# A change to a kernel

A Trainium2 kernel in raw Bass. Each change is traced through the code before it is run; then its result is given, and at the end why.

## The inputs

From the reference program:

~~~python
kernel_name = 'mk_seq_preln_d1_jaxref_r2_0b256b'
~~~

The reference program's inputs, by name, type and shape:

~~~text
L0_attn_x: float32 [8, 2048, 512]
L0_attn_A_log: float32 [512, 16]
L0_attn_D: float32 [512]
L0_attn_x_proj_w: float32 [96, 512]
L0_attn_dt_proj_w: float32 [512, 64]
L0_attn_dt_proj_b: float32 [512]
L0_ffn_weight_q: int8 [512, 512]
L0_ffn_weight_scale: float32 [512]
L0_ffn_bias: float32 [512]
~~~

## The kernel

This version passes the check below. Parts that the changes do not touch are left out, as marked.

~~~python
import concourse.bass as bass
from concourse import mybir
from contextlib import ExitStack
PERIOD = 1000
PLACES = {
        "act_b": (-254, -225, -223, -180, -180, -169, -139, -106, -105, -62, -29, 24, 33, 33, 72, 72, 108,
        108, 146, 157, 241, 241, 241, 241, 252, 361, 367, 382, 382, 385, 401, 518, 554, 554, 554, 555, 564,
        565, 582, 590, 675, 700),
        "add_b": (1370,),
        "add_c": (2141,),
        "aggr0": (-1134,),
        "amax": (1155,),
        "ascale": (1263,),
        "b_c": (-452,),
        "bc_out": (-478,),
        "bias_p": (20000, 20001, 20002, 20003),
        "carry": (32, 51, 110, 154, 208, 294, 329, 354, 528, 560, 594, 645, 663, 754, 829, 932),
        "centre": (1370, 1370, 1371, 1380),
        "d_t": (-442, -407, -375, -369),
        "decay": (-186, -185, -149, -113, -61, -58, -33, -7, -6, 30, 37, 37, 37, 37, 62, 62, 62, 109, 129,
        139, 142, 142, 142, 142, 180, 197, 197, 197, 222, 222, 222, 280, 280, 284, 299, 303, 347, 347, 414,
        470, 472, 509, 515, 515, 520, 530, 530, 537, 600, 633, 635, 635, 662, 662, 662, 662, 662, 662, 662,
# ... lines 23 to 79 left out
FIRST = {
# ... lines 81 to 152 left out
LAST = {
# ... lines 154 to 196 left out
def build(nc, cs, dg, b4, x, a_log, d_skip, wxp, wdt, dt_b, wq, ws, bias, out):
# ... lines 198 to 202 left out
    ALU = mybir.AluOpType
    ACT = mybir.ActivationFunctionType
    B, LB, D, NS = x.shape[0], 2048, 512, 16
    L = 512
    T = L // 128
    KB = D // 128
    NCH = B * LB // L
    CPB = LB // L
    END = NCH - 1
    MAGIC = 12582912.0
    NX = 4
    ROWS = {2: 4, 5: 4, 8: 4, 11: 4, 14: 4, 15: 2}
    DIAG = tuple(ROWS)
    SCALED = tuple(n for n in range(NS) if ROWS.get(n, 0) < T)
    BYACT = tuple((n, j) for n in SCALED for j in range(ROWS.get(n, 0), T))
    NPB = 3
    NXP = 1
    NXA = T - NXP
    NB, NDG = len(SCALED), len(DIAG)
    W = NDG * T * 128
    NA, ND, NG, NR = 7, 3, 2, 4
    xf = x.rearrange("b l d -> (b l) d")
    of = out.rearrange("b l d -> (b l) d")
    AX = mybir.AxisListType
    ctx = ExitStack()
    with ctx:
        def sb(name, shape, dt=fp32):
            return ctx.enter_context(nc.sbuf_tensor(name, shape, dt))
        def ps(name, shape, dt=fp32):
            return ctx.enter_context(nc.psum_tensor(name, shape, dt))
        def sem(name):
            return ctx.enter_context(nc.semaphore(name))
        X = [sb(f"X{i}", [128, T, D]) for i in range(NX)]
        XN = [sb(f"XN{i}", [128, T, D]) for i in range(2)]
        DEL = [sb(f"DEL{i}", [128, KB, L]) for i in range(2)]
        CB = sb("CB", [128, 4 * NG, L])
        XT = sb("XT", [128, KB, L])
        XP = sb("XP", [97, L])
        BC = [sb(f"BC{i}", [128, T, NS]) for i in range(2)]
        A = [sb(f"A{i}", [128, KB, L]) for i in range(NA)]
        DB = [sb(f"DB{i}", [128, T, D]) for i in range(ND)]
        DG = sb("DG", [128, NR, T, 128])
        CAR = sb("CAR", [128, NS, KB])
        C = sb("C", [128, T, D])
        QT = sb("QT", [128, T, KB, 128], bf16)
        ST = sb("ST", [128, T, 6])
        MV = sb("MV", [128, T, 2])
        SX = sb("SX", [128, 3, T])
        SM = sb("SM", [128, 4, T])
        PW = sb("PW", [128, 4, T])
        RO = sb("RO", [128, 4, T])
        AM = sb("AM", [128, 4, T])
        ones = sb("ones", [128, 128])
        eps = sb("eps", [128, 2])
        idf = sb("idf", [128, 128])
        wqb = sb("wqb", [128, KB, D], bf16)
        wxs = sb("wxs", [128, KB, 96])
        wds = sb("wds", [97, D])
        al = sb("al", [128, KB, NS])
        ae = sb("ae", [128, KB, NS])
        an = sb("an", [128, KB, NS])
        dd = sb("dd", [128, KB, 128])
        dks = sb("dks", [128, KB])
        wsb = sb("wsb", [128, D])
        bib = sb("bib", [128, D])
        one = sb("one", [1, 128], bf16)
        big = sb("big", [1, D], bf16)
        CQ = C[:, 0:T // 2, :].rearrange("p t d -> p (t d)").bitcast(int16)
        CT = C[:, T // 2:T, :].rearrange("p t d -> p (t d)").bitcast(int16).rearrange("p (b r) -> p b r", r=128)
        PB = [ps(f"PB{i}", [128, L]) for i in range(NPB)]
        Y = [ps(f"Y{i}", [128, D]) for i in range(T)]
        PM = ps("PM", [128, 512])
        s_w = sem("s_w")
        s_w2 = sem("s_w2")
        s_w3 = sem("s_w3")
        s_xl = [sem(f"s_xl{i}") for i in range(NX)]
        s_x0 = [sem(f"s_x0{j}") for j in range(T)]
        s_id = sem("s_id")
        s_one = sem("s_one")
        s_zero = sem("s_zero")
        s_zd = [sem(f"s_zd{i}") for i in range(2)]
        s_ae = sem("s_ae")
        s_an = sem("s_an")
        s_wb = sem("s_wb")
        s_db = sem("s_db")
        s_car = sem("s_car")
        s_mul = sem("s_mul")
        s_mg = sem("s_mg")
        s_cs = sem("s_cs")
        s_cb = [sem(f"s_cb{i}") for i in range(NG)]
        s_dgs = sem("s_dgs")
        s_dgl = [sem(f"s_dgl{i}") for i in range(NR)]
        s_dd = sem("s_dd")
        s_dy = sem("s_dy")
        s_y = sem("s_y")
        s_exp = sem("s_exp")
        s_tb = sem("s_tb")
        s_th = sem("s_th")
        s_scan = sem("s_scan")
        s_bn = sem("s_bn")
        s_ag = sem("s_ag")
        s_nm = sem("s_nm")
        s_sq = sem("s_sq")
        s_rs = sem("s_rs")
        s_sh = sem("s_sh")
        s_lv = sem("s_lv")
        s_st = sem("s_st")
        s_xn = sem("s_xn")
        s_xnp = sem("s_xnp")
        s_xt = sem("s_xt")
        s_xe = sem("s_xe")
        s_xd = sem("s_xd")
        s_xp = sem("s_xp")
        s_xpe = sem("s_xpe")
        s_bct = sem("s_bct")
        s_bce = sem("s_bce")
        s_dt = sem("s_dt")
        s_del = sem("s_del")
        s_dlt = sem("s_dlt")
        s_du = sem("s_du")
        s_c = sem("s_c")
        s_cl = sem("s_cl")
        s_am = sem("s_am")
        s_la = sem("s_la")
        s_ro = sem("s_ro")
        s_ir = sem("s_ir")
        s_qu = sem("s_qu")
        s_as = sem("s_as")
        s_k = sem("s_k")
        s_pv = sem("s_pv")
        s_z = sem("s_z")
        s_zm = sem("s_zm")
        s_ep = sem("s_ep")
        s_big = sem("s_big")
        s_qt = sem("s_qt")
        s_tr = sem("s_tr")
        s_qe = sem("s_qe")
        s_mm = sem("s_mm")
        s_o = sem("s_o")
        s_xb = sem("s_xb")
        s_fp = sem("s_fp")
        s_fv = sem("s_fv")
        s_end = sem("s_end")
        s_oa = sem("s_oa")
        s_op = sem("s_op")
        s_b4 = sem("s_b4")
        s_xo = [sem(f"s_xo{i}") for i in range(2)]
        s_ab = [sem(f"s_ab{i}") for i in range(2)]
        s_ac = [sem(f"s_ac{i}") for i in range(2)]
        block = ctx.enter_context(nc.Block())
        def bank(p, i):
            return PM if p else Y[i]
        def bank_q(p, j):
            return PM if p < END else Y[j]
        def place(name, i, p):
            if p == 0 and i < len(FIRST.get(name, ())):
                return FIRST[name][i]
            if p == END and name in LAST:
                return PERIOD * p + LAST[name][i]
            return PERIOD * p + PLACES[name][i]
        def run(**tasks):
            for _, name, i, p in sorted((place(name, i, p), name, i, p) for name in tasks
                                        for i in range(len(PLACES[name])) for p in range(NCH)):
                tasks[name](p, i)
        def car_done(s):
            full, k = divmod(s + 1, NS)
            return (full - full // CPB) * NS + (k if full % CPB != CPB - 1 else 0)
        def scaled(s):
            full, k = divmod(s + 1, NS)
            return full * NB + len([n for n in SCALED if n < k])
        def loaded(p):
            return 16 * (p // NX + (1 if p % NX else 0))
        def rows(p):
            return XN[(p + 1) % 2] if p == END else C
        def diag_unit(e):
            return NS * (e // NDG) + DIAG[e % NDG]
        def scaled_unit(m):
            return NS * (m // NB) + SCALED[m % NB]
        @block.sync
        def _(sp):
            def load(p):
                i = p % NX
                if p >= NX:
                    sp.wait_ge(s_xo[(p - NX) % 2], 16 * ((p - NX) // 2 + 1))
                    sp.wait_ge(s_c, T * (p - NX + 1))
                sp.dma_start(X[i][:, :, :], xf[p * L:(p + 1) * L, :].rearrange("(t p) d -> p t d", p=128))\
                  .then_inc(s_xl[i], 16)
            def later(p):
                if p >= 2:
                    load(p)
            def store_c(p):
                sp.wait_ge(s_xpe, p + 1)
                if p >= 2:
                    for q in range(4 * p - 4 - NG, 4 * p - 4):
                        sp.wait_ge(s_cb[q % NG], 16 * (q // NG + 1))
                sp.dma_start(cs[p % 2], XP[80:96, :]).then_inc(s_cs, 16)
            def load_c(p, q):
                sp.wait_ge(s_cs, 16 * (p + 1))
                i = 4 * p + q
                if i >= NG:
                    sp.wait_ge(s_mul, 4 * (i - NG) + 4)
                sp.dma_start(CB[:, 4 * (i % NG):4 * (i % NG) + 4, :],
                             cs[p % 2, 4 * q:4 * q + 4, :].partition_broadcast(128)).then_inc(s_cb[i % NG], 16)
            def store_g(p):
                sp.wait_ge(s_bce, p + 1)
                if p <= 1:
                    sp.wait_ge(s_zd[p], 16)
                if p >= 2:
                    for e in range(NDG * (p - 2), NDG * (p - 1)):
                        sp.wait_ge(s_dgl[e % NR], 16 * (e // NR + 1))
                diagonals = dg[p % 2, 0:128 * (W + 1)].rearrange("(p w) -> p w", w=W + 1)[:, 0:W]\
                    .rearrange("p (n j c) -> p n j c", n=NDG, c=128)
                for d, n in enumerate(DIAG):
                    sp.dma_start(diagonals[:, d, :, 0], BC[p % 2][:, :, n], allow_slow_non_contiguous=True)\
                      .then_inc(s_dgs, 16)
            def load_g(p, d):
                e = NDG * p + d
                sp.wait_ge(s_dgs, 16 * NDG * (p + 1))
                if e >= NR:
                    sp.wait_ge(s_tb, 4 * diag_unit(e - NR) + 4)
                elif e == NR - 1:
                    sp.wait_ge(s_zd[1], 16)
                sp.dma_start(DG[:, e % NR, :, :],
                             dg[p % 2, 0:128 * W].rearrange("(p n j c) -> p n j c", p=128, n=NDG, c=128)[:, d, :, :])\
                  .then_inc(s_dgl[e % NR], 16)
            def put_x(p):
                if p == END:
                    return
                sp.wait_ge(s_y, T * (p + 1))
                sp.dma_start(of[p * L:(p + 1) * L, :].rearrange("(t p) d -> p t d", p=128), X[p % NX][:, :, :])\
                  .then_inc(s_xo[p % 2], 16)
            def turn(p):
                if p == END:
                    return
                sp.wait_ge(s_c, T * (p + 1))
                sp.dma_start_transpose(CT, CQ).then_inc(s_tr, 16)
            def blank(i, r):
                sp.dma_start(dg[i, 0:128 * W].rearrange("(p n w) -> p n w", p=128, n=NDG),
                             DG[:, r, :, :].rearrange("p j c -> p (j c)").unsqueeze(1).broadcast_to([128, NDG, T * 128]))\
                  .then_inc(s_zd[i], 16)
# ... lines 443 to 452 left out
            def late(p, i):
                if p:
                    return
                if i == 1:
                    blank(1, NR - 1)
# ... lines 458 to 467 left out
            def put_last(p, j):
                if p == END:
                    sp.wait_ge(s_fp if j < 2 else s_fv, j % 2 + 1)
                    sp.dma_start(of[p * L + j * 128:p * L + (j + 1) * 128, :], rows(p)[:, j, :]).then_inc(s_end, 16)
            run(put_last=put_last, late=late, turn=lambda p, i: turn(p), load=lambda p, i: later(p), store_c=lambda p, i: store_c(p), load_c=load_c,
                store_g=lambda p, i: store_g(p), load_g=load_g, put_x=lambda p, i: put_x(p))
# ... lines 474 to 480 left out
        def _(gp):
# ... lines 482 to 493 left out
            gp.wait_ge(s_one, 1)
            gp.affine_select(out=idf[:, :], in_=ones[:, :], compare_op=ALU.is_equal, fill=0.0,
                             base=0, pattern=[[-1, 128]], channel_multiplier=1).then_inc(s_id, 1)
            def shift0(p):
                gp.wait_ge(s_rs, p + 1)
                if p >= 1:
                    gp.wait_ge(s_xn, NXA * p)
                gp.tensor_tensor(SM[:, 3, :], SM[:, 2, :], SM[:, 1, :], ALU.mult).then_inc(s_sh, 1)
            def xn_p(p, i):
                j = NXA + i
                if i == 0:
                    gp.wait_ge(s_sh, p + 1)
                    if p >= 2:
                        gp.wait_ge(s_tb, 4 * NS * (p - 1))
                gp.tensor_scalar(XN[p % 2][:, j, :], X[p % NX][:, j, :], SM[:, 2, j:j + 1], SM[:, 3, j:j + 1],
                                 ALU.mult, ALU.add).then_inc(s_xnp, 1)
                if p == 0 and i == NXP - 1:
                    skip()
            def skip():
                gp.wait_ge(s_ae, 1)
                gp.tensor_scalar(an[:, :, :], ae[:, :, :], -1.0, 1.0, ALU.mult, ALU.mult).then_inc(s_an, 1)
                gp.wait_ge(s_id, 1)
                gp.wait_ge(s_w, 80)
                for g in range(KB):
                    gp.tensor_scalar(dd[:, g, :], idf[:, :], dks[:, g:g + 1], 1.0, ALU.mult, ALU.mult).then_inc(s_dd, 1)
            def ascale(p):
                if p >= 1:
                    gp.wait_ge(s_st, p)
                gp.wait_ge(s_ir, p + 1)
                gp.tensor_tensor(PW[:, 3, :], PW[:, 1, :], RO[:, 3, :], ALU.mult).then_inc(s_qu, 1)
                gp.wait_ge(s_qu, p + 1)
                gp.tensor_tensor(RO[:, 1, :], PW[:, 3, :], RO[:, 2, :], ALU.add).then_inc(s_as, 1)
                gp.wait_ge(s_as, p + 1)
                gp.wait_ge(s_pv, p + 1)
                gp.tensor_tensor(AM[:, 0, :], RO[:, 0, :], RO[:, 1, :], ALU.mult).then_inc(s_z, 1)
                gp.wait_ge(s_z, p + 1)
                if p >= 1:
                    gp.wait_ge(s_oa, T * p)
                gp.tensor_scalar(AM[:, 1, :], AM[:, 0, :], 2e-6 * D, 1.0 / (254.0 * D), ALU.max, ALU.mult).then_inc(s_zm, 1)
            def step(p):
                if p == END:
                    gp.wait_ge(s_st, p)
                gp.wait_ge(s_k, p + 1)
                gp.tensor_tensor(AM[:, 3, :], AM[:, 2, :], RO[:, 0, :], ALU.mult).then_inc(s_st, 1)
            def times_c(k, n):
                s = NS * k + n
                if s == NS * NCH - 1:
                    gp.wait_ge(s_cb[s // 4 % NG], 16 * (s // 4 // NG + 1))
                    for g in range(KB):
                        gp.wait_ge(s_scan, 4 * s + g + 1)
                        gp.tensor_tensor(A[s % NA][:, g, :], A[s % NA][:, g, :], CB[:, s % (4 * NG), :],
                                         ALU.mult).then_inc(s_mg, 1)
                    return
                if k % CPB != CPB - 1:
                    gp.wait_ge(s_car, car_done(s))
                else:
                    gp.wait_ge(s_scan, 4 * (s + 1))
                gp.wait_ge(s_cb[s // 4 % NG], 16 * (s // 4 // NG + 1))
                gp.tensor_tensor(A[s % NA][:, :, :], A[s % NA][:, :, :],
                                 CB[:, s % (4 * NG), :].unsqueeze(1).broadcast_to([128, KB, L]), ALU.mult).then_inc(s_mul, 1)
            def centre(p, j):
                if p == END:
                    return
                if j == 0:
                    gp.wait_ge(s_st, p + 1)
                    gp.wait_ge(s_nm, p + 1)
                gp.tensor_scalar(CQ[:, j * D:(j + 1) * D], X[p % NX][:, j, :], SX[:, 1, j:j + 1], AM[:, 3, j:j + 1],
                                 ALU.add, ALU.mult).then_inc(s_c, 1)
            def scale_p(p):
                if p == END:
                    return
                gp.wait_ge(s_oa, T * (p + 1))
                gp.wait_ge(s_w3, 32)
                gp.tensor_tensor(C[:, :, :], C[:, :, :], wsb[:, :].unsqueeze(1).broadcast_to([128, T, D]), ALU.mult)\
                  .then_inc(s_op, 1)
            def add_b(p):
                if p == END:
                    return
                if p == 0:
                    gp.wait_ge(s_b4, 16)
                gp.wait_ge(s_xo[p % 2], 16 * (p // 2 + 1))
                gp.dma_start(of[p * L:(p + 1) * L, :].rearrange("(p t) d -> p (t d)", p=128),
                             b4.rearrange("t d -> (t d)").partition_broadcast(128), accum_op=ALU.add).then_inc(s_ab[p % 2], 16)
            def add_c(p):
                if p == END:
                    return
                gp.wait_ge(s_op, p + 1)
                gp.wait_ge(s_ab[p % 2], 16 * (p // 2 + 1))
                gp.dma_start(of[p * L:(p + 1) * L, :].rearrange("(t p) d -> p t d", p=128), C[:, :, :],
                             accum_op=ALU.add).then_inc(s_ac[p % 2], 16)
            def bias_p(p, j):
                if p == END:
                    gp.wait_ge(s_cl, T)
                    gp.wait_ge(s_w3, 32)
                    gp.tensor_tensor(X[p % NX][:, j, :], X[p % NX][:, j, :], bib[:, :], ALU.add).then_inc(s_xb, 1)
            def last_p(p, j):
                if p == END:
                    gp.wait_ge(s_o, j + 1)
                    gp.wait_ge(s_xb, j + 1)
                    gp.tensor_tensor(rows(p)[:, j, :], rows(p)[:, j, :], X[p % NX][:, j, :], ALU.add).then_inc(s_fp, 1)
            run(bias_p=bias_p, last_p=last_p, shift0=lambda p, i: shift0(p), xn_p=xn_p, ascale=lambda p, i: ascale(p), step=lambda p, i: step(p), centre=centre,
                times_c=times_c, scale_p=lambda p, i: scale_p(p), add_b=lambda p, i: add_b(p), add_c=lambda p, i: add_c(p))
        @block.scalar
        def _(act):
            act.preload_act_table_set("natural_log_exp_and_others")
            def decay(k, i):
                n, g = divmod(i, KB)
                s = NS * k + n
                if n == 0:
                    act.wait_ge(s_del, KB * k + g + 1)
                    if k == 0:
                        act.wait_ge(s_an, 1)
                if g == 0 and s >= NA:
                    act.wait_ge(s_th, 4 * (s - NA + 1))
                act.activation(A[s % NA][:, g, :], DEL[k % 2][:, g, :], ACT.Exp, scale=an[:, g, n:n + 1])\
                   .then_inc(s_exp, 1)
            def carry(k, n):
                s = NS * k + n
                if k % CPB != CPB - 1:
                    act.wait_ge(s_scan, 4 * (s + 1))
                    act.activation(CAR[:, n, :], A[s % NA][:, :, L - 1], ACT.Copy).then_inc(s_car, 1)
            def act_b(k, i):
                n, j = BYACT[i]
# ... lines 617 to 621 left out
                if j == ROWS.get(n, 0):
                    if m >= ND:
                        act.wait_ge(s_tb, 4 * scaled_unit(m - ND) + 4)
                i = act.activation(DB[m % ND][:, j, :], XN[k % 2][:, j, :], ACT.Copy, scale=BC[k % 2][:, j, n:n + 1])
                if j == T - 1:
                    i.then_inc(s_db, 1)
            def log0(p):
                act.wait_ge(s_ag, T * (p + 1))
                if p == 0:
                    act.wait_ge(s_one, 3)
                else:
                    act.wait_ge(s_sh, p)
                act.activation(SM[:, 0, :], MV[:, :, 1], ACT.Ln, bias=eps[:, 0:1]).then_inc(s_ep, 1)
                act.activation(SM[:, 1, :], MV[:, :, 0], ACT.Copy, scale=-1.0).then_inc(s_ep, 1)
            def rstd0(p):
                act.wait_ge(s_ep, 2 * p + 2)
                if p >= 1:
                    act.wait_ge(s_xn, NXA * p)
                    act.wait_ge(s_xnp, NXP * p)
                act.activation(SM[:, 2, :], SM[:, 0, :], ACT.Exp, scale=-0.5).then_inc(s_rs, 1)
            def square(p, j):
                act.wait_ge(s_y, T * p + j + 1)
                if j == 0:
                    act.wait_ge(s_wb, 2)
                    if p == END:
                        act.wait_ge(s_tb, 4 * NS * p)
                    elif p >= 1:
                        act.wait_ge(s_ac[(p - 1) % 2], 16 * ((p - 1) // 2 + 1))
                        act.wait_ge(s_pv, p)
                act.activation(rows(p)[:, j, :], X[p % NX][:, j, :], ACT.Square, bias=SX[:, 0, j:j + 1], scale=-float(D),
                               accum_out=SX[:, 2, j:j + 1]).then_inc(s_sq, 1)
            def var1(p):
                act.wait_ge(s_sq, T * (p + 1))
                if p >= 1:
                    act.wait_ge(s_c, T * p)
                    act.wait_ge(s_st, p)
                act.activation(PW[:, 0, :], SX[:, 2, :], ACT.Ln, bias=eps[:, 0:1], scale=1.0 / D ** 3).then_inc(s_lv, 1)
                act.activation(SX[:, 1, :], SX[:, 0, :], ACT.Copy, scale=-1.0 / D).then_inc(s_nm, 1)
                act.wait_ge(s_lv, p + 1)
                act.activation(RO[:, 0, :], PW[:, 0, :], ACT.Exp, scale=-0.5).then_inc(s_pv, 1)
            def root(p):
                act.wait_ge(s_am, p + (T if p == END else 1))
                if p >= 1:
                    act.wait_ge(s_as, p)
                act.activation(PW[:, 2, :], PW[:, 1, :], ACT.Ln, bias=eps[:, 1:2]).then_inc(s_la, 1)
                act.wait_ge(s_la, p + 1)
                act.activation(RO[:, 2, :], PW[:, 2, :], ACT.Exp, scale=0.5).then_inc(s_ro, 1)
            def xn(p, j):
                if j == 0:
                    act.wait_ge(s_sh, p + 1)
                    if p >= 2:
                        act.wait_ge(s_tb, 4 * NS * (p - 1))
                act.activation(XN[p % 2][:, j, :], X[p % NX][:, j, :], ACT.Identity, bias=SM[:, 3, j:j + 1],
                               scale=SM[:, 2, j:j + 1]).then_inc(s_xn, 1)
                if p == 0 and j == NXA - 1:
                    act.wait_ge(s_w, 80)
                    act.activation(ae[:, :, :], al[:, :, :], ACT.Exp).then_inc(s_ae, 1)
            def xt_out(p, g):
                n = KB * p + g
                if p > 0 or g % 2 == 0:
                    act.wait_ge(s_xt, n + 1)
                    if g == 0 and p >= 1:
                        act.wait_ge(s_dy, T * p)
                    act.activation(XT[:, g, :], bank(p, g)[:, :], ACT.Copy).then_inc(s_xe, 1)
                if p == 0 and g == KB - 1:
                    act.preload_act_table_set("softplus")
            def xp_out(p):
                act.wait_ge(s_xp, p + 1)
                if p >= 1:
                    act.wait_ge(s_dt, KB * p)
                    act.wait_ge(s_cs, 16 * p)
                act.activation(XP[0:96, :], PM[0:96, :], ACT.Copy).then_inc(s_xpe, 1)
            def bc_out(p):
                act.wait_ge(s_bct, p + 1)
                if p >= 2:
                    act.wait_ge(s_dgs, 16 * NDG * (p - 1))
                act.activation(BC[p % 2][:, :, :], PM[:, :].rearrange("p (t e) -> p t e", t=T)[:, :, 64:80],
                               ACT.Copy).then_inc(s_bce, 1)
            def delta(p, g):
                act.wait_ge(s_dt, KB * p + g + 1)
                if g == 0 and p >= 2:
                    act.wait_ge(s_exp, 4 * NS * (p - 1))
                    act.wait_ge(s_dlt, T * (p - 1))
                act.activation(DEL[p % 2][:, g, :], bank(p, g)[:, :], ACT.Softplus).then_inc(s_del, 1)
                if g == KB - 1:
                    act.preload_act_table_set("natural_log_exp_and_others")
            def scale_a(p, j):
                if p == END:
                    return
                act.wait_ge(s_mm, T * p + j + 1)
                act.wait_ge(s_k, p + 1)
                act.activation(C[:, j, :], bank_q(p, j)[:, :], ACT.Copy, scale=AM[:, 1, j:j + 1]).then_inc(s_oa, 1)
            def qt_out(p, j):
                if p == END:
                    act.wait_ge(s_qt, j + 1)
                    if j == 0:
                        act.wait_ge(s_mm, T * p)
                    act.activation(QT[:, j, :, :].rearrange("p k l -> p (k l)"), Y[j][:, :], ACT.Copy,
                                   bias=-MAGIC).then_inc(s_qe, 1)
                elif j == 0:
                    act.wait_ge(s_tr, 16 * (p + 1))
                    if p >= 1:
                        act.wait_ge(s_mm, T * p)
                    act.activation(QT[:, :, :, :].rearrange("p t k l -> p (t k l)"), CT.rearrange("p b r -> p (b r)"), ACT.Copy)\
                       .then_inc(s_qe, 1)
            run(xn=xn, square=square, log0=lambda p, i: log0(p), rstd0=lambda p, i: rstd0(p), var1=lambda p, i: var1(p), root=lambda p, i: root(p),
                xt_out=xt_out, delta=delta,
                xp_out=lambda p, i: xp_out(p), bc_out=lambda p, i: bc_out(p),
                qt_out=qt_out, scale_a=scale_a, decay=decay, act_b=act_b,
                carry=carry)
        @block.tensor
        def _(pe):
            pe.wait_ge(s_id, 1)
            for i in range(40):
                pe.transpose(PM[:, 0:128], idf[:, :], idf[:, :])
            def tb(k, i):
                n, g = divmod(i, KB)
                s = NS * k + n
                if g == 0:
                    if n in DIAG:
                        pe.wait_ge(s_du, T * (k + 1))
                        e = NDG * k + DIAG.index(n)
                        pe.wait_ge(s_dgl[e % NR], 16 * (e // NR + 1))
                    if n in SCALED:
                        pe.wait_ge(s_db, scaled(s))
                u = 4 * s + g
                if u >= NPB:
                    pe.wait_ge(s_scan, u - NPB + 1)
                for j in range(T):
                    if j < ROWS.get(n, 0):
                        i = pe.matmul(PB[u % NPB][:, j * 128:(j + 1) * 128], XN[k % 2][:, j, g * 128:(g + 1) * 128],
                                      DG[:, (NDG * k + DIAG.index(n)) % NR, j, :], start=True, stop=True)
                    else:
                        i = pe.transpose(PB[u % NPB][:, j * 128:(j + 1) * 128],
                                         DB[(scaled(s) - 1) % ND][:, j, g * 128:(g + 1) * 128], idf[:, :])
                i.then_inc(s_tb, 1)
            def th(k, i):
                n, j = divmod(i, T)
                s = NS * k + n
                if j == 0:
                    if s == NS * NCH - 1:
                        pe.wait_ge(s_mg, KB)
                    else:
                        pe.wait_ge(s_mul, s + 1)
                if n == 0:
                    if k >= 1:
                        pe.wait_ge(s_y, T * (k - 1) + j + 1)
                    else:
                        pe.wait_ge(s_dd, KB)
                    for g in range(KB):
                        i = pe.matmul(Y[j][:, g * 128:(g + 1) * 128], XT[:, g, j * 128:(j + 1) * 128], dd[:, g, :],
                                      start=(g == 0), stop=False, skip_group_check=True)
                    i.then_inc(s_dy, 1)
                for g in range(KB):
                    i = pe.matmul(Y[j][:, g * 128:(g + 1) * 128], A[s % NA][:, g, j * 128:(j + 1) * 128], idf[:, :],
                                  is_transpose=True, start=False, stop=(n == NS - 1), skip_group_check=True)
                i.then_inc(s_th, 1)
            def idle(p, i):
                if p == END:
                    if i == 0:
                        pe.wait_ge(s_y, T * NCH)
                        pe.wait_ge(s_oa, T * END)
                    elif i == 1:
                        pe.wait_ge(s_sq, T * NCH)
                    elif i == 2:
                        pe.wait_ge(s_as, NCH)
                    else:
                        pe.wait_ge(s_k, NCH)
                    for _ in range((16, 22, 12, 6)[i]):
                        pe.transpose(PM[:, 0:128], idf[:, :], idf[:, :])
            def warm(p, i):
                if p == 0:
                    if i == 0:
                        pe.wait_ge(s_bce, 1)
                    for _ in range(8):
                        pe.transpose(PM[:, 0:128], idf[:, :], idf[:, :])
            def x_t(p, g):
                if g == 0:
                    pe.wait_ge(s_xn, NXA * (p + 1))
                    pe.wait_ge(s_xnp, NXP * (p + 1))
                    if p >= 1:
                        pe.wait_ge(s_du, T * p)
                    if p >= 3:
                        pe.wait_ge(s_oa, T * (p - 2))
                elif p:
                    pe.wait_ge(s_xe, KB * p + g - 2)
                for j in range(T):
                    i = pe.transpose(bank(p, g)[:, j * 128:(j + 1) * 128], XN[p % 2][:, j, g * 128:(g + 1) * 128],
                                     idf[:, :])
                i.then_inc(s_xt, 1)
            def x_p(p, g):
                if p == 0:
                    pe.wait_ge(s_xd if g % 2 else s_xe, g // 2 + 1)
                    pe.wait_ge(s_w, 80)
                elif g == 0:
                    pe.wait_ge(s_xe, KB * (p + 1) - 2)
                i = pe.matmul(PM[0:96, :], wxs[:, g, :], XT[:, g, :], start=(g == 0), stop=(g == KB - 1))
                if g == KB - 1:
                    i.then_inc(s_xp, 1)
            def b_c(p):
                pe.wait_ge(s_xpe, p + 1)
                for j in range(T):
                    i = pe.transpose(PM[:, j * 128:j * 128 + 96], XP[0:96, j * 128:(j + 1) * 128], idf[0:96, 0:96])
                i.then_inc(s_bct, 1)
            def d_t(p, g):
                if g == 0:
                    if p == 0:
                        pe.wait_ge(s_xpe, 1)
                        pe.wait_ge(s_one, 5)
                    else:
                        pe.wait_ge(s_bce, p + 1)
                elif p:
                    pe.wait_ge(s_del, KB * p + g)
                pe.matmul(bank(p, g)[:, :], wds[:, g * 128:(g + 1) * 128], XP[:, :], start=True, stop=True)\
                  .then_inc(s_dt, 1)
            def dl_t(p, j):
                if j == 0:
                    pe.wait_ge(s_del, KB * (p + 1))
                elif p:
                    pe.wait_ge(s_du, T * p + j)
                for g in range(KB):
                    i = pe.transpose(bank(p, j)[:, g * 128:(g + 1) * 128], DEL[p % 2][:, g, j * 128:(j + 1) * 128],
                                     idf[:, :])
                i.then_inc(s_dlt, 1)
            def q_t(p, j):
                if p < END:
                    return
                pe.wait_ge(s_cl, j + 1)
                if j == 0:
                    pe.wait_ge(s_big, 2)
                    pe.wait_ge(s_du, T * NCH)
                    pe.wait_ge(s_oa, T * p)
                pe.matmul(Y[j][:, :], one[:, :], big[:, :], start=True, stop=False, skip_group_check=True)
                for g in range(KB):
                    i = pe.matmul(Y[j][:, g * 128:(g + 1) * 128], rows(p)[:, j, g * 128:(g + 1) * 128], idf[:, :],
                                  is_transpose=True, start=False, stop=(g == KB - 1), skip_group_check=True)
                i.then_inc(s_qt, 1)
            def q_mm(p, j):
                n = T * p + j
                if p == END:
                    pe.wait_ge(s_qe, p + j + 1)
                elif j == 0:
                    pe.wait_ge(s_qe, p + 1)
                    pe.wait_ge(s_du, T * min(p + 3, NCH))
                    if p >= 1:
                        pe.wait_ge(s_oa, T * p)
                else:
                    pe.wait_ge(s_oa, n)
                if n == 0:
                    pe.wait_ge(s_wb, 2)
                for g in range(KB):
                    i = pe.matmul(bank_q(p, j)[:, :], QT[:, j, g, :], wqb[:, g, :], start=(g == 0), stop=(g == KB - 1))
                i.then_inc(s_mm, 1)
            run(idle=idle, warm=warm, x_t=x_t, x_p=x_p, d_t=d_t, b_c=lambda p, i: b_c(p), dl_t=dl_t, q_t=q_t, q_mm=q_mm, tb=tb, th=th)
        @block.vector
        def _(dve):
            def weights(p, h):
                if p:
                    return
                dve.wait_ge(s_w2, 16 * (h + 1))
                low = C[:, :, :].rearrange("p t d -> p (t d)").bitcast(int32)\
                    .rearrange("p (k o two) -> p k o two", k=2, two=2)[:, :, :, 0]
                dve.tensor_copy(wqb[:, 2 * h:2 * h + 2, :], low).then_inc(s_wb, 1)
            def xt_d(p, i):
                if p == 0:
                    g = 2 * i + 1
                    dve.wait_ge(s_xt, g + 1)
                    dve.tensor_copy(XT[:, g, :], bank(p, g)[:, :]).then_inc(s_xd, 1)
            def scan(k, i):
                n, g = divmod(i, KB)
                s = NS * k + n
                dve.wait_ge(s_exp, 4 * s + g + 1)
                dve.wait_ge(s_tb, 4 * s + g + 1)
                init = 0.0
                if k % CPB:
                    if g == 0:
                        dve.wait_ge(s_car, car_done(s - NS))
                    init = CAR[:, n, g:g + 1]
                dve.tensor_tensor_scan(A[s % NA][:, g, :], A[s % NA][:, g, :], PB[(4 * s + g) % NPB][:, :], init,
                                       ALU.mult, ALU.add).then_inc(s_scan, 1)
            def gather(p, j):
                dve.wait_ge(s_th, 4 * NS * (p + 1) - 3 + j)
                if j == 0 and p >= 1:
                    dve.wait_ge(s_sq, T * p)
                    dve.wait_ge(s_nm, p)
                dve.scalar_tensor_tensor(X[p % NX][:, j, :], Y[j][:, :], 1.0, X[p % NX][:, j, :], ALU.mult, ALU.add,
                                         accum_out=SX[:, 0, j:j + 1]).then_inc(s_y, 1)
            def stats(p, j):
                n = T * p + j
                if p == 0:
                    dve.wait_ge(s_x0[j], 16)
                elif j == 0:
                    dve.wait_ge(s_xl[p % NX], loaded(p))
                    dve.wait_ge(s_ag, T * p)
                dve.bn_stats(ST[:, j, :], X[p % NX][:, j, :]).then_inc(s_bn, 1)
            def aggr(p):
                dve.wait_ge(s_bn, T * (p + 1))
                if p >= 1:
                    dve.wait_ge(s_ep, 2 * p)
                for i in range(T):
                    dve.bn_aggr(MV[:, i, :], ST[:, i, :]).then_inc(s_ag, 1)
            def du(p, j):
                n = T * p + j
                dve.wait_ge(s_dlt, n + 1)
                dve.tensor_tensor(XN[p % 2][:, j, :], bank(p, j)[:, :], XN[p % 2][:, j, :], ALU.mult).then_inc(s_du, 1)
            def amax(p):
                if p >= 1:
                    dve.wait_ge(s_as, p)
                if p == END:
                    for j in range(T):
                        dve.wait_ge(s_sq, T * p + j + 1)
                        dve.tensor_reduce(PW[:, 1, j:j + 1], rows(p)[:, j, :], AX.X, ALU.max).then_inc(s_am, 1)
                else:
                    dve.wait_ge(s_sq, T * (p + 1))
                    dve.tensor_reduce(PW[:, 1, :], C[:, :, :], AX.X, ALU.max).then_inc(s_am, 1)
            def inv(p):
                dve.wait_ge(s_ro, p + 1)
                if p >= 1:
                    dve.wait_ge(s_qu, p)
                dve.reciprocal(RO[:, 3, :], RO[:, 2, :]).then_inc(s_ir, 1)
            def scales(p):
                dve.wait_ge(s_zm, p + 1)
                if p >= 1:
                    dve.wait_ge(s_st, p)
                dve.reciprocal(AM[:, 2, :], AM[:, 1, :]).then_inc(s_k, 1)
            def last_q(p, j):
                if p == END:
                    dve.wait_ge(s_st, p + 1)
                    dve.wait_ge(s_nm, p + 1)
                    dve.tensor_scalar(rows(p)[:, j, :], X[p % NX][:, j, :], SX[:, 1, j:j + 1], AM[:, 3, j:j + 1],
                                      ALU.add, ALU.mult).then_inc(s_cl, 1)
            def scale_out(p, j):
                n = T * p + j
                if p < END:
                    return
                dve.wait_ge(s_mm, n + 1)
                dve.scalar_tensor_tensor(rows(p)[:, j, :], bank_q(p, j)[:, :], AM[:, 1, j:j + 1], wsb[:, :],
                                         ALU.mult, ALU.mult).then_inc(s_o, 1)
            def last_v(p, i):
                j = i + 2
                if p == END:
                    dve.wait_ge(s_o, j + 1)
                    dve.wait_ge(s_xb, j + 1)
                    dve.tensor_tensor(rows(p)[:, j, :], rows(p)[:, j, :], X[p % NX][:, j, :], ALU.add).then_inc(s_fv, 1)
            run(last_v=last_v, xt_d=xt_d, stats0=stats, aggr0=lambda p, i: aggr(p), gather=gather, du=du, amax=lambda p, i: amax(p),
                scale_out=scale_out, inv=lambda p, i: inv(p), scales=lambda p, i: scales(p),
                weights=weights, last_q=last_q, scan=scan)
_INS = ["x", "a_log", "d_skip", "wxp", "wdt", "dt_b", "wq", "ws", "bias"]
def kernel(L0_attn_x, L0_attn_A_log, L0_attn_D, L0_attn_x_proj_w, L0_attn_dt_proj_w, L0_attn_dt_proj_b,
           L0_ffn_weight_q, L0_ffn_weight_scale, L0_ffn_bias):
    import numpy as _np
    import concourse.bacc as _bacc
    from concourse import mybir as _mybir
    from concourse.bass_utils import run_bass_kernel_spmd as _run
    nc = _bacc.Bacc("TRN2", target_bir_lowering=False, num_devices=1)
    host = [L0_attn_x, L0_attn_A_log, _np.asarray(L0_attn_D).reshape(4, 128).T, _np.asarray(L0_attn_x_proj_w).T, _np.asarray(L0_attn_dt_proj_w).T,
            _np.asarray(L0_attn_dt_proj_b).reshape(1, 512), _np.asarray(L0_ffn_weight_q).T, L0_ffn_weight_scale, L0_ffn_bias]
    arrays, args = {}, []
    for name, a in zip(_INS, host):
        a = _np.ascontiguousarray(a)
        if a.dtype.kind in "iu":
            a = a.astype(_np.int64)
        arrays[f"in_{name}"] = a
        args.append(nc.dram_tensor(f"in_{name}", a.shape, _mybir.dt.from_np(a.dtype), kind="ExternalInput").ap())
    o = nc.dram_tensor("out_0", (8, 2048, 512), _mybir.dt.float32, kind="ExternalOutput").ap()
    cs = nc.dram_tensor("c_rows", (2, 16, 512), _mybir.dt.float32).ap()
    dg = nc.dram_tensor("b_diag", (2, 128 * 3073), _mybir.dt.float32).ap()
    b4 = nc.dram_tensor("bias_rows", (4, 512), _mybir.dt.float32).ap()
    build(nc, cs, dg, b4, *args, o)
    r = _run(nc, [arrays], core_ids=[0])
    return r.results[0]["out_0"]
~~~

## The check

Each version is built for the chip and then run in the instruction-level simulator with its race detector on. The run must end, and the outputs must be finite and agree with the reference within bounds. A version can fail by a data race, a semaphore race, a deadlock, NaN or inf, wrong values, a read of memory that it has not written, or a refusal by the build. The simulator fills memory that was never written with NaN and refuses most reads of bytes that still belong to an earlier tile.

## Change 1, to the kernel above

~~~diff
--- before.py
+++ after.py
@@ -270,7 +270,8 @@
         CQ = C[:, 0:T // 2, :].rearrange("p t d -> p (t d)").bitcast(int16)
         CT = C[:, T // 2:T, :].rearrange("p t d -> p (t d)").bitcast(int16).rearrange("p (b r) -> p b r", r=128)
         PB = [ps(f"PB{i}", [128, L]) for i in range(NPB)]
-        Y = [ps(f"Y{i}", [128, D]) for i in range(T)]
+        YR = ps("YR", [128, T // 2, 2, D])
+        Y = [YR[:, i // 2, i % 2, :] for i in range(T)]
         PM = ps("PM", [128, 512])
         s_w = sem("s_w")
         s_w2 = sem("s_w2")
@@ -350,6 +351,8 @@
         s_ab = [sem(f"s_ab{i}") for i in range(2)]
         s_ac = [sem(f"s_ac{i}") for i in range(2)]
         block = ctx.enter_context(nc.Block())
+        def chan(rows, g):
+            return rows.rearrange("p (m g) -> p m g", g=KB)[:, :, g]
         def bank(p, i):
             return PM if p else Y[i]
         def bank_q(p, j):
@@ -749,15 +752,18 @@
                     pe.wait_ge(s_scan, u - NPB + 1)
                 for j in range(T):
                     if j < ROWS.get(n, 0):
-                        i = pe.matmul(PB[u % NPB][:, j * 128:(j + 1) * 128], XN[k % 2][:, j, g * 128:(g + 1) * 128],
+                        i = pe.matmul(PB[u % NPB][:, j * 128:(j + 1) * 128], chan(XN[k % 2][:, j, :], g),
                                       DG[:, (NDG * k + DIAG.index(n)) % NR, j, :], start=True, stop=True)
                     else:
                         i = pe.transpose(PB[u % NPB][:, j * 128:(j + 1) * 128],
-                                         DB[(scaled(s) - 1) % ND][:, j, g * 128:(g + 1) * 128], idf[:, :])
+                                         chan(DB[(scaled(s) - 1) % ND][:, j, :], g), idf[:, :])
                 i.then_inc(s_tb, 1)
             def th(k, i):
                 n, j = divmod(i, T)
                 s = NS * k + n
+                at = [[chan(YR[:, j // 2, r, (j % 2) * 256:(j % 2) * 256 + 256], g) for r in range(2)]
+                      for g in range(KB)]
+                half = [slice(64 * r, 64 * r + 64) for r in range(2)]
                 if j == 0:
                     if s == NS * NCH - 1:
                         pe.wait_ge(s_mg, KB)
@@ -765,16 +771,18 @@
                         pe.wait_ge(s_mul, s + 1)
                 if n == 0:
                     if k >= 1:
-                        pe.wait_ge(s_y, T * (k - 1) + j + 1)
+                        pe.wait_ge(s_y, T * (k - 1) + 2 * (j // 2) + 2)
                     else:
                         pe.wait_ge(s_dd, KB)
                     for g in range(KB):
-                        i = pe.matmul(Y[j][:, g * 128:(g + 1) * 128], XT[:, g, j * 128:(j + 1) * 128], dd[:, g, :],
-                                      start=(g == 0), stop=False, skip_group_check=True)
+                        for r in range(2):
+                            i = pe.matmul(at[g][r], XT[half[r], g, j * 128:(j + 1) * 128], dd[half[r], g, half[r]],
+                                          start=(g == 0 and j % 2 == 0), stop=False, skip_group_check=True)
                     i.then_inc(s_dy, 1)
                 for g in range(KB):
-                    i = pe.matmul(Y[j][:, g * 128:(g + 1) * 128], A[s % NA][:, g, j * 128:(j + 1) * 128], idf[:, :],
-                                  is_transpose=True, start=False, stop=(n == NS - 1), skip_group_check=True)
+                    for r in range(2):
+                        i = pe.matmul(at[g][r], A[s % NA][half[r], g, j * 128:(j + 1) * 128], idf[half[r], half[r]],
+                                      is_transpose=True, start=False, stop=(n == NS - 1), skip_group_check=True)
                 i.then_inc(s_th, 1)
             def idle(p, i):
                 if p == END:
@@ -806,7 +814,7 @@
                 elif p:
                     pe.wait_ge(s_xe, KB * p + g - 2)
                 for j in range(T):
-                    i = pe.transpose(bank(p, g)[:, j * 128:(j + 1) * 128], XN[p % 2][:, j, g * 128:(g + 1) * 128],
+                    i = pe.transpose(bank(p, g)[:, j * 128:(j + 1) * 128], chan(XN[p % 2][:, j, :], g),
                                      idf[:, :])
                 i.then_inc(s_xt, 1)
             def x_p(p, g):
@@ -840,7 +848,7 @@
                 elif p:
                     pe.wait_ge(s_du, T * p + j)
                 for g in range(KB):
-                    i = pe.transpose(bank(p, j)[:, g * 128:(g + 1) * 128], DEL[p % 2][:, g, j * 128:(j + 1) * 128],
+                    i = pe.transpose(chan(bank(p, j)[:, :], g), DEL[p % 2][:, g, j * 128:(j + 1) * 128],
                                      idf[:, :])
                 i.then_inc(s_dlt, 1)
             def q_t(p, j):
@@ -900,11 +908,13 @@
                 dve.tensor_tensor_scan(A[s % NA][:, g, :], A[s % NA][:, g, :], PB[(4 * s + g) % NPB][:, :], init,
                                        ALU.mult, ALU.add).then_inc(s_scan, 1)
             def gather(p, j):
-                dve.wait_ge(s_th, 4 * NS * (p + 1) - 3 + j)
+                dve.wait_ge(s_th, 4 * NS * (p + 1) - 3 + (j | 1))
                 if j == 0 and p >= 1:
                     dve.wait_ge(s_sq, T * p)
                     dve.wait_ge(s_nm, p)
-                dve.scalar_tensor_tensor(X[p % NX][:, j, :], Y[j][:, :], 1.0, X[p % NX][:, j, :], ALU.mult, ALU.add,
+                rows_x = X[p % NX][:, j, :].rearrange("p (r c) -> p r c", r=2)
+                sums = YR[:, j // 2, :, (j % 2) * 256:(j % 2) * 256 + 256]
+                dve.scalar_tensor_tensor(rows_x, sums, 1.0, rows_x, ALU.mult, ALU.add,
                                          accum_out=SX[:, 0, j:j + 1]).then_inc(s_y, 1)
             def stats(p, j):
                 n = T * p + j
@@ -974,8 +984,10 @@
     from concourse import mybir as _mybir
     from concourse.bass_utils import run_bass_kernel_spmd as _run
     nc = _bacc.Bacc("TRN2", target_bir_lowering=False, num_devices=1)
-    host = [L0_attn_x, L0_attn_A_log, _np.asarray(L0_attn_D).reshape(4, 128).T, _np.asarray(L0_attn_x_proj_w).T, _np.asarray(L0_attn_dt_proj_w).T,
-            _np.asarray(L0_attn_dt_proj_b).reshape(1, 512), _np.asarray(L0_ffn_weight_q).T, L0_ffn_weight_scale, L0_ffn_bias]
+    order = _np.arange(512).reshape(128, 4).T.reshape(512)
+    host = [L0_attn_x, _np.asarray(L0_attn_A_log)[order], _np.asarray(L0_attn_D)[order].reshape(4, 128).T,
+            _np.asarray(L0_attn_x_proj_w).T[order], _np.asarray(L0_attn_dt_proj_w).T[:, order],
+            _np.asarray(L0_attn_dt_proj_b)[order].reshape(1, 512), _np.asarray(L0_ffn_weight_q).T, L0_ffn_weight_scale, L0_ffn_bias]
     arrays, args = {}, []
     for name, a in zip(_INS, host):
         a = _np.ascontiguousarray(a)
~~~

### Trace

1. The hunks, in order.
- H1: `YR` is one PSUM tensor `[128, 2, 2, 512]` fp32; `Y[i]` becomes the view `YR[:, i // 2, i % 2, :]`.
- H2: helper `chan(rows, g)` selects elements `4m + g` of a row.
- H3: `tb` reads `XN` and `DB` through `chan`.
- H4: `th` gets `at`, `half`, a new `s_y` wait, matmuls split in two halves `r`, and a new `start` condition.
- H5: `x_t` reads `XN` through `chan`.
- H6: `dl_t` writes `bank(p, j)` through `chan`.
- H7: `gather` waits on `s_th` with `j | 1` and reads `sums` over two banks.
- H8: the host permutes `A_log`, `D`, `x_proj_w`, `dt_proj_w` and `dt_b` by `order`.

2. PSUM space (H1). `YR` holds 4 × 512 × 4 = 8192 bytes per partition, four banks. `PB` takes 3 × 2048 and `PM` 2048. The total is 16384 bytes, the full 8 banks, as before. `Y[i]` is row `2a + r = i` of 2048 bytes, one bank each when `YR` starts on a bank boundary. It is allocated after three whole-bank tensors. `Y[j][:, :]` slices a two-dimensional view, so `xt_out`, `q_t` and `q_mm` keep their shapes.

3. Permutation (H2, H8). `order[g*128 + m] = 4m + g`: order[0] = 0, order[1] = 4, order[128] = 1, order[511] = 511. `chan(rows, g)[m]` is element `4m + g`. After `x_t`, `XT[m, g, :]` is channel `4m + g`. The loads of `wxs`, `wds`, `al` and `dks` are left out. The printed uses take block `g` with partition `m`, as in `wds[:, g * 128:(g + 1) * 128]` and `dks[:, g:g + 1]`, which is permuted position `g*128 + m`. Both sides name channel `4m + g`. `wq`, `ws` and `bias` stay natural, and `q_t` works on natural rows.

4. `dl_t` (H6). `DEL[m, g, tokens]` is transposed into columns `4m + g` of the bank, so `du` multiplies natural order by natural `XN`. Does the stepped output land at its addresses? The Trainium skill, "PSUM — Partial Sum Buffer", limits the paired-slot behaviour to transposes of 1- or 2-byte elements, and these are fp32. Four values of `g` cover all 512 columns, so `du` reads nothing unwritten. The `s_dlt` and `s_du` counts are unchanged.

5. `tb` and `x_t` (H3, H5). The operand keeps shape `[128, 128]` with an element step of 4 inside the partition row. `PB` partition `m` then carries channel `4m + g`, which matches `A[:, g, :]` built from `DEL[:, g, :]` and `an[:, g, n]`. The outputs and waits are untouched.

6. Layout of `at` (H4, H7). `at[g][r]` is bank `2(j // 2) + r`, columns `(j % 2)*256 + 4m' + g`, with m' from 0 to 63. The source partitions are `64r + m'`, channel `256r + 4m' + g`. `gather` reads `sums[r, c]` against `rows_x[r, c]`, channel `256r + c`. For r = 1, m' = 63, g = 3, the column is 255 and the channel 511. The indices agree. `dd[half, g, half]` is the diagonal block of `idf * dks`, written by `skip` and waited on through `s_dd >= KB`.

7. Written-bits. For n = 0, j = 0, g = 0, `start` is true for r = 0 (bank 0) and r = 1 (bank 1), and each clears its whole bank on all 128 output partitions. The matmuls for g = 1 to 3 find clear bits and overwrite. The transposes of `A` then add. For j = 1, `start` is false and columns 256 to 511 are still clear, so the first write overwrites. This holds if `th` index 0 precedes index 1. The places are left out; `run` breaks ties by `i`, and the `s_th` counts of the passing code rest on index order. Pair j = 2, 3 behaves the same way on banks 2 and 3. No later `start` touches an open group.

8. Reader against writer. `th(k, 4n + j)` brings `s_th` to 64k + 4n + j + 1. `gather(0, 0)` and `gather(0, 1)` wait for 62, which is `th` n = 15, j = 1, the last write to banks 0 and 1. `gather(0, 2)` and `gather(0, 3)` wait for 64. At p = 31 the values are 2046 and 2048. In the other direction, `th(1, 0)` and `th(1, 1)` wait for `s_y >= 2`, both readers of banks 0 and 1; j = 2, 3 wait for 4. At k = 31 these are 122 and 124. Both directions cover the whole pair of banks. For chunk 0, `th(0, 0)` now also writes bank 1, last read by `du(0, 1)`. An earlier `tb` for n = 2 waits `s_du >= T * (k + 1)`; where it is placed before `th(0, 0)` is left out. The data chain also reaches it: `th(0, 0)` waits `s_mul >= 1`, which follows the scans of n = 0 on the vector queue. At END, `q_t` waits `s_cl`, which follows `s_sq` and all of `s_y`.

9. New cycles? `gather(p, 0)` now needs `th` index 61 instead of 60. That instruction has no wait of its own, since j = 1 and n = 15. `th(k + 1, 0)` now needs `gather(k, 1)`. A cycle could come from a vector instruction placed before `gather(k, 1)` that waits on a TensorE instruction placed after `th(k + 1, 0)`, such as `scan` on `tb`. It could also come from a `tb` placed before index 61 that waits on a `scan` placed after `gather(p, 0)`. Those places are left out, so the question stays open.

10. Row tiles. Operands at partitions 0 to 63 and 64 to 127 put r = 0 and r = 1 in different row tiles. The Trainium skill, "PSUM — Partial Sum Buffer", states that two TensorE writes from different row tiles of one tiling mode into one bank and quadrant collide unless synchronised. Within `th`, r = 0 always writes banks 0 or 2 and r = 1 banks 1 or 3, so each bank has one row tile. Is another TensorE writer adjacent to these banks? `tb` writes `PB`, and `bank(p, g)` is `PM` for p ≥ 1. The other TensorE writers of `Y` are `x_t`, `d_t` and `dl_t` at p = 0, and `q_t` and `q_mm` at END; each is separated from `th` by the semaphore chains of step 8. `XT[half[r]]` with `dd[half[r]]`, and `A[half[r]]` with `idf[half[r], half[r]]`, start on the same partition, 0 or 64. The output starts at partition 0 with 64 columns inside one bank.

11. `gather` operands. There is one PSUM input, `sums`, with a later step of 512 elements inside `YR`'s own 2048-element row. `rows_x` is a contiguous view of the same bytes as before. `accum_out` sums all 512 elements of the instruction, which is the row sum that `var1` divides by `D`. No wait was removed.

12. Weighing. No fault follows from the printed lines. The possible ones, ranked: a build refusal of the 64-row fp32 accumulating transpose with a stepped PSUM output, on which the Trainium skill does not say; then a hang from the unseen places in step 9. The riskiest new access is the `start=True` matmul of `th(k, 0)` on banks that two `gather` calls read. It is closed by `pe.wait_ge(s_y, T * (k - 1) + 2 * (j // 2) + 2)`. The forecast is a pass.

Verdict before the run: it passes the check (chance of passing: 66 in 100).

### Result

The version passed the check. It also gave the right result on a Trainium2 chip.

## Why change 1 passed

A near version failed with a data race:

~~~text
PsumBankConflict: PSUM bank conflict (core 0): DVE READ(YR) and the earlier PE WRITE(YR) both use PSUM bank 3, partitions 0-31, and nothing orders them: the earlier instruction is PE instruction #1063 and engine DVE is only synchronized with PE instructions through #1056.
Prior Instruction I-13402 :  PE Matmult out=[dt.float32@YR_set+259:[[2048, 128], [4, 64]]] in=[dt.float32@idf_set:[[128, 64], [1, 64]], dt.float32@A1_set+1664:[[2048, 64], [1, 128]]] start_tensor_calc=False stop_tensor_calc=True is_transpose=True tile_size=(64, 128) tile_position=(0, 0) 
[cut]
~~~

From that version to this one:

~~~diff
--- before.py
+++ after.py
@@ -271,5 +271,5 @@
         CT = C[:, T // 2:T, :].rearrange("p t d -> p (t d)").bitcast(int16).rearrange("p (b r) -> p b r", r=128)
         PB = [ps(f"PB{i}", [128, L]) for i in range(NPB)]
-        YR = ps("YR", [128, 2, T // 2, D])
+        YR = ps("YR", [128, T // 2, 2, D])
         Y = [YR[:, i // 2, i % 2, :] for i in range(T)]
         PM = ps("PM", [128, 512])
@@ -762,5 +762,5 @@
                 n, j = divmod(i, T)
                 s = NS * k + n
-                at = [[chan(YR[:, r, j // 2, (j % 2) * 256:(j % 2) * 256 + 256], g) for r in range(2)]
+                at = [[chan(YR[:, j // 2, r, (j % 2) * 256:(j % 2) * 256 + 256], g) for r in range(2)]
                       for g in range(KB)]
                 half = [slice(64 * r, 64 * r + 64) for r in range(2)]
@@ -909,10 +909,10 @@
                                        ALU.mult, ALU.add).then_inc(s_scan, 1)
             def gather(p, j):
-                dve.wait_ge(s_th, 4 * NS * (p + 1) - 3 + j)
+                dve.wait_ge(s_th, 4 * NS * (p + 1) - 3 + (j | 1))
                 if j == 0 and p >= 1:
                     dve.wait_ge(s_sq, T * p)
                     dve.wait_ge(s_nm, p)
                 rows_x = X[p % NX][:, j, :].rearrange("p (r c) -> p r c", r=2)
-                sums = YR[:, :, j // 2, (j % 2) * 256:(j % 2) * 256 + 256]
+                sums = YR[:, j // 2, :, (j % 2) * 256:(j % 2) * 256 + 256]
                 dve.scalar_tensor_tensor(rows_x, sums, 1.0, rows_x, ALU.mult, ALU.add,
                                          accum_out=SX[:, 0, j:j + 1]).then_inc(s_y, 1)
~~~

The weakest place is the sharing of PSUM banks. After the change, token blocks `j = 0, 1` write disjoint column halves of the same two banks of `YR`, and `j = 2, 3` share the other two. The rule comes from the Trainium skill, "PSUM — Partial Sum Buffer": two engines on one bank and quadrant collide even at disjoint columns, so the guard is by bank, not by address. The message enforces the same rule.

The line that keeps it right is `dve.wait_ge(s_th, 4 * NS * (p + 1) - 3 + (j | 1))`. At p = 0, `gather(0, 0)` waits for 62, the completion of `th` at n = 15, j = 1, the last write to those banks.

The near version waited with `+ j`, which gives 61. The prior instruction is a stepped transpose at `YR_set+259`, column 256 + 3: j odd, g = 3, with `stop_tensor_calc=True`, so n = 15. VectorE was synchronised through #1056 and the writer is #1063, inside the next group of 8 matmuls. The pair is likely `gather(0, 0)` against `th` index 61. In the original kernel `+ j` was enough because each `Y[j]` had its own bank. `pe.wait_ge(s_y, T * (k - 1) + 2 * (j // 2) + 2)` guards the opposite direction.

The trace in hindsight. Step 8 decided it: its counts recompute (62 and 64 at p = 0, 2046 and 2048 at p = 31, 122 and 124 at k = 31). Step 12 named the `s_y` direction as riskiest; the near version broke in the `s_th` direction, which step 8 had closed. Steps 3, 7, 8 (the chunk-0 part) and 9 rested on left-out loads or places. The result settles both doubts of step 12: the build accepts the 64-row transpose with stepped output, and the run ends. The chip run also gave the right result.

To carry over. When a change makes several PSUM accumulators share a bank at disjoint columns, recount every reader's wait so it covers the last TensorE write to the whole bank. Recount every writer's wait so it covers all earlier readers of that bank.
